# A change to a kernel

A Trainium2 kernel in raw Bass. Each change is traced through the code before it is run; then its result is given, and at the end why.

## The inputs

The reference program's inputs, by name, type and shape:

~~~text
x: float32 [4, 512, 512]
ctx_1024: float32 [4, 512, 256]
L0_xattn_in_proj_w: float32 [512, 256]
L0_xattn_conv_w: float32 [512, 4]
L0_xattn_conv_b: float32 [512]
L0_xattn_x_proj_w: float32 [48, 512]
L0_xattn_dt_proj_w: float32 [512, 16]
L0_xattn_dt_proj_b: float32 [512]
L0_xattn_A_log: float32 [512, 16]
L0_xattn_D: float32 [512]
L0_ffn_wa: float32 [512, 16]
L0_ffn_rg: float32 [16, 512, 256]
L0_ffn_rgb: float32 [16, 256]
L0_ffn_rw1: float32 [16, 512, 256]
L0_ffn_rb1: float32 [16, 256]
L0_ffn_rw2: float32 [16, 256, 512]
L0_ffn_rb2: float32 [16, 512]
L0_ffn_sg: float32 [2, 512, 256]
L0_ffn_sgb: float32 [2, 256]
L0_ffn_sw1: float32 [2, 512, 256]
L0_ffn_sb1: float32 [2, 256]
L0_ffn_sw2: float32 [2, 256, 512]
L0_ffn_sb2: float32 [2, 512]
~~~

## The kernel

This version passes the check below. Parts that the changes do not touch are left out, as marked.

~~~python
from contextlib import ExitStack
import concourse.bass as bass
from concourse import mybir
F32 = mybir.dt.float32
I32 = mybir.dt.int32
U32 = mybir.dt.uint32
ALU = mybir.AluOpType
ACT = mybir.ActivationFunctionType
AX_X = mybir.AxisListType.X
P = 128
BANK = 512
B, L, D = 4, 512, 512
DM, DI, DS, DR, DC = 256, 512, 16, 16, 4
E, SH, F, TOPK = 16, 2, 256, 2
T = B * L
NT = T // P
LT = L // P
EC = DI // P
KC = D // P
MC = DM // P
FC = F // P
STEPS = B * DS
NBLK = (T * TOPK + E * (P - 1)) // P
SLOTS = 3
RING = 4
XD = DR + 2 * DS
EPS = 1e-5
def kernel_body(nc, x, ctx_t, in_proj_t, conv_w, conv_b, x_proj_t, dt_proj_t, dt_b,
# ... lines 29 to 32 left out
    with ExitStack() as ctx:
        def sb(name, shape, dt=F32):
            return ctx.enter_context(nc.sbuf_tensor(name, shape, dt))
        def sem(name):
            return ctx.enter_context(nc.semaphore(name))
        ps = ctx.enter_context(nc.psum_tensor("ps", [P, 8, BANK], F32))
        r0 = sb("r0", [P, 10240])
        ru = sb("ru", [P, EC * T])
        rd = sb("rd", [P, EC * T])
        rt = sb("rt", [P, NT * DI])
        acc = sb("acc", [P, NT, DI])
        def view(region, start, *shape):
            n = 1
            for s in shape:
                n *= s
            v = region[:, start:start + n]
            if len(shape) == 2:
                v = v.rearrange("p (a b) -> p a b", b=shape[1])
            if len(shape) == 3:
                v = v.rearrange("p (a b c) -> p a b c", b=shape[1], c=shape[2])
            return v
# ... lines 54 to 56 left out
        delta = view(rd, 0, EC, T)
# ... lines 58 to 66 left out
        decay = view(r0, 0, 2, EC, L)
        state = view(r0, 4096, 2, EC, L)
        dbu_t = view(ru, 0, 2, LT, DI)
        MAC = LT - 1
        xb = (view(r0, 8192, LT, D), view(r0, 0, LT, D))
        xn = (view(r0, 6144, LT, D), view(r0, 2048, LT, D))
        gate = view(r0, 4096, EC, L)
        SIDE_BANK = (4, 5, 6, 7)
        xn_t = view(rd, 0, KC, T)
# ... lines 76 to 88 stand in the diff
        down_w = view(r0, SLOTS * KC * 2 * F, SLOTS, FC * D).rearrange("p s (c d) -> p s c d", c=FC)
        ident = sb("ident", [P, P])
        before = sb("before", [P, P])
# ... lines 92 to 98 left out
        nega = sb("nega", [P, EC, DS])
        bc = sb("bc", [P, NT, XD])
        bcol = sb("bcol", [P, 2, LT])
        wa_sb = sb("wa_sb", [P, KC, E])
# ... lines 103 to 109 stand in the diff
        shift = sb("shift", [P, 4])
        var_eps = sb("var_eps", [P, 4])
        stats2 = sb("stats2", [P, 4, 6])
# ... lines 113 to 124 left out
        pair = sb("pair", [P, TOPK, NT, 2])
        pad_i = sb("pad_i", [NBLK, P], I32)
        iota_i = sb("iota_i", [P, 48], I32)
        iota_f = sb("iota_f", [P, 48])
        tok_i = sb("tok_i", [P, NT], I32)
# ... lines 130 to 137 stand in the diff
        slot_base = sb("slot_base", [P, E])
        place = sb("place", [P, NT, E])
        picked = sb("picked", [P, TOPK, NT, E])
        slot_f = sb("slot_f", [P, TOPK, NT])
        slot = sb("slot", [P, TOPK, NT], U32)
        blk_cmp = sb("blk_cmp", [P, NBLK, E])
        blk_f = sb("blk_f", [P, NBLK])
        blk_e = sb("blk_e", [P, NBLK], I32)
        blk_new = sb("blk_new", [P, NBLK])
        blk_run = sb("blk_run", [P, NBLK])
        blk_load = sb("blk_load", [P, NBLK], I32)
        blk_slot = sb("blk_slot", [P, NBLK], I32)
        pair_r = sb("pair_r", [NBLK, P, 2])
        ids = sb("ids", [P, NBLK], U32)
        row_w = sb("row_w", [P, NBLK])
        names = """
        waits_passed loaded_first loaded_scan loaded_bias loaded_shared loaded_sdown id_zero
        ctx_0 ctx_1 ctx_2 ctx_3
# ... lines 156 to 174 stand in the diff
            return tensor[:, bass.ds(t, 1)].rearrange("p o n -> p (o n)")
        def since(eng, semaphore, count):
            if not (isinstance(count, int) and count <= 0):
                eng.wait_ge(semaphore, count)
        def wait_apart(eng, semaphore, count):
            eng.wait_ge(semaphore, count)
            eng.sem_inc(S["waits_passed"], 1)
        block = ctx.enter_context(nc.Block())
        ds = bass.ds
        @block.sync
        def _(sp):
            s = S
            sp.dma_start(inp_sb, in_proj_t).then_inc(s["loaded_first"], 16)
            sp.dma_start(convw_sb[:], conv_w).then_inc(s["loaded_first"], 16)
            sp.dma_start(convb_sb[:], conv_b).then_inc(s["loaded_first"], 16)
            for b in range(B):
                sp.dma_start(ctx_sb[:, :, b * L:(b + 1) * L], ctx_t[:, :, b * L:(b + 1) * L]).then_inc(s[f"ctx_{b}"], 16)
            sp.dma_start(xproj_sb[:], x_proj_t).then_inc(s["loaded_scan"], 16)
            sp.dma_start(dtproj_sb[:], dt_proj_t).then_inc(s["loaded_scan"], 16)
            sp.dma_start(dtb_sb[:], dt_b).then_inc(s["loaded_scan"], 16)
            sp.dma_start(dskip_sb[:], d_skip).then_inc(s["loaded_scan"], 16)
            sp.dma_start(nega[:], a_log).then_inc(s["loaded_scan"], 16)
            sp.dma_start(wa_sb[:], wa).then_inc(s["loaded_shared"], 16)
# ... lines 198 to 204 stand in the diff
            sp.dma_start(sup_sb, s_up).then_inc(s["loaded_shared"], 16)
            sp.wait_ge(s["mac_done"], MAC * STEPS)
            sp.dma_start(xb[1], x[1]).then_inc(s["x_odd"], 16)
            sp.dma_start(sdown_sb, s_down).then_inc(s["loaded_sdown"], 16)
            sp.dma_start(b1_all, r_b1.unsqueeze(0).to_broadcast([P, E, 2 * F])).then_inc(s["loaded_bias"], 16)
            for b in range(B):
# ... lines 211 to 223 left out
            def load(weights, r_weights, loaded, j, r):
# ... lines 225 to 227 left out
                sp.dma_start(weights[:, ds(slot_j, 1)], r_weights[ds(e, 1)], cond=new).then_inc(s[f"{loaded}_{r}"], 16)
# ... lines 229 to 232 left out
            def load_down(j, r):
                if not isinstance(j, int) or j >= SLOTS:
                    wait_apart(sp, s["o_ready"], j - SLOTS + 1)
                load(down_w, r_down, "down", j, r)
            load_up(0, 0)
            load_up(1, 1)
            load_up(2, 2)
            load_down(0, 0)
# ... lines 241 to 246 stand in the diff
            with sp.Fori(1, (NBLK - 2) // RING) as jj:
                for r in range(RING):
                    load_up(RING * jj + r + 2, (r + 2) % RING)
                    load_down(RING * jj + r, r)
            for j in range((NBLK - 2) // RING * RING, NBLK):
# ... lines 252 to 255 left out
        def _(pool):
            s = S
            pool.memset(ident[:], 0.0).then_inc(s["consts_zeroed"], 1)
# ... lines 259 to 261 left out
            pool.iota(pad_i[:], [[1, P]], base=T, channel_multiplier=0).then_inc(s["consts_zeroed"], 1)
# ... lines 263 to 272 left out
            pool.dma_start(xn_dram[T:T + P, :], no_rows).then_inc(s["pad_stored"], 16)
            pool.dma_start(out[T:T + P, :], no_rows).then_inc(s["pad_stored"], 16)
            pool.dma_start(pair_dram.rearrange("(j p) o -> j (p o)", p=P),
                           pair_r[:].rearrange("j p o -> j (p o)")).then_inc(s["id_zero"], 16)
            pool.tensor_copy(iota_f[:], iota_i[:]).then_inc(s["consts_made"], 1)
            pool.tensor_copy(tok_f[:], tok_i[:]).then_inc(s["consts_made"], 1)
            pool.wait_ge(s["loaded_scan"], 16 * 5)
            for ec in range(EC):
                pool.tensor_scalar(diag_d[:, ec], ident[:], dskip_sb[:, ec:ec + 1], 1.0, ALU.mult,
                                   ALU.mult).then_inc(s["diag_made"], 1)
            def less_lost(b):
# ... lines 284 to 286 left out
                pool.tensor_tensor(d, d, e_abs[:, b % 2], ALU.subtract).then_inc(s["relu_less"], 1)
            def delta_u(b):
                pool.wait_ge(s["delta_ready"], b + 1)
                pool.wait_ge(s["xd_ready"], b + 1)
                pool.wait_ge(s["dsk_ready"], LT * (b + 1))
                ub = u[:, :, b * L:(b + 1) * L]
                pool.tensor_tensor(ub, delta[:, :, b * L:(b + 1) * L], ub, ALU.mult).then_inc(s["du_made"], 1)
            less_lost(0)
            less_lost(1)
            delta_u(0)
            delta_u(1)
            def rstd_first(b):
                pool.wait_ge(s["ln1_var"], b + 1)
# ... lines 300 to 307 stand in the diff
            def turned_products(b, n, half):
                k = b * DS + n
                since(pool, s["dbu_ready"], EC * (k - 1))
                pool.tensor_copy(bcol[:, half], bc[:, b * LT:(b + 1) * LT, ds(n + DR, 1)].rearrange(
                    "p t o -> p (t o)")).then_inc(s["bcol_ready"], 1)
                wait_apart(pool, s["bcol_ready"], k + 1)
                for lt in range(LT):
                    pool.tensor_scalar(dbu_t[:, half, lt], du_t[:, b * LT + lt], bcol[:, half, lt:lt + 1],
                                       1.0, ALU.mult, ALU.mult).then_inc(s["dbut_ready"], 1)
            def add_product(b, n, half):
                k = b * DS + n
                wait_apart(pool, s["prod_made"], k + 1)
                since(pool, s["prod_added"], k)
                pool.tensor_tensor(acc[:, b * LT + MAC], acc[:, b * LT + MAC], prod[:, half], ALU.add).then_inc(s["prod_added"], 1)
            LAG = 3
            for b in range(B):
                for n in range(4):
                    turned_products(b, n, n % 2)
                    k = b * DS + n - LAG
                    if k >= 0:
                        add_product(k // DS, k % DS, k % 2)
                with pool.Fori(2, DS // 2) as nn:
                    for half in range(2):
                        turned_products(b, 2 * nn + half, half)
# ... lines 332 to 338 stand in the diff
                pool.wait_ge(s["ln2_var"], b + 1)
                pool.tensor_tensor(rstd2[:], var_eps2[:], minus_half[:], ALU.pow).then_inc(s["ln2_rstd"], 1)
            def base(b):
                for lt in range(LT):
                    t = b * LT + lt
                    pool.wait_ge(s["xn_ready"], t + 1)
                    pool.tensor_tensor(acc[:, t], acc[:, t], xn[b % 2][:, lt], ALU.add).then_inc(s["base_xn"], 1)
                    pool.wait_ge(s["base_xn"], t + 1)
                    pool.tensor_tensor(acc[:, t], acc[:, t], sb2_sb[:, 0], ALU.add).then_inc(s["base_ready"], 1)
# ... lines 348 to 355 left out
            pool.wait_ge(s["weights_ready"], TOPK)
            pool.wait_ge(s["id_zero"], 16)
            for k in range(TOPK):
                for t in range(NT):
                    pool.indirect_dma_start(out=pair_dram, out_offset=bass.IndirectOffsetOnAxis(slot[:, k, t:t + 1], 0),
                                            in_=pair[:, k, t, :], in_offset=None).then_inc(s["ids_stored"], 16)
# ... lines 362 to 365 left out
            pool.wait_ge(s["sh_ready"], SH * FC * B)
            def fetch(j):
                pool.indirect_dma_start(out=xg[:, j % RING], out_offset=None, in_=xn_dram,
                                        in_offset=bass.IndirectOffsetOnAxis(ids[:, j:j + 1], 0)).then_inc(
                                            s[f"xg_{j % RING}"], 16)
# ... lines 371 to 380 stand in the diff
            for j in range(NBLK):
                if j + RING < NBLK:
                    pool.wait_ge(s["xgt_ready"], j + 1)
                    fetch(j + RING)
                pool.wait_ge(s["y_ready"], j + 1)
                if j > 0:
                    pool.wait_ge(s["y_even" if j % 2 else "y_odd"], 16 * ((j + 1) // 2))
                pool.indirect_dma_start(out=out, out_offset=bass.IndirectOffsetOnAxis(ids[:, j:j + 1], 0),
                                        in_=y_sb[:, j % 2], in_offset=None, compute_op=ALU.add).then_inc(
                                            s["y_odd" if j % 2 else "y_even"], 16)
            pool.wait_ge(s["y_even"], 16 * ((NBLK + 1) // 2))
            pool.wait_ge(s["y_odd"], 16 * (NBLK // 2))
        @block.scalar
        def _(act):
            s = S
            act.wait_ge(s["loaded_scan"], 16 * 5)
            act.activation(nega[:], nega[:], ACT.Exp).then_inc(s["alog_exp"], 1)
            act.wait_ge(s["alog_exp"], 1)
            act.mul(nega[:], nega[:], -1.0).then_inc(s["nega_made"], 1)
            act.wait_ge(s["loaded_first"], 16 * 3)
            act.preload_act_table(ACT.Silu)
            def last_tap(i):
                act.wait_ge(s["proj_ready"], i + 1)
                since(act, s["u_ready"], i - 3)
                act.activation(conv[:, i % 4], ps[:, PROJ_BANK[i % 4]], ACT.Identity, bias=convb_sb[:, i % EC:i % EC + 1],
                               scale=convw_sb[:, i % EC, DC - 1:DC]).then_inc(s["conv_first"], 1)
# ... lines 407 to 438 left out
            def exponential(b):
# ... lines 440 to 446 left out
                act.activation(e_abs[:, b % 2], e_abs[:, b % 2], ACT.Exp, scale=-1.0).then_inc(s["exp_made"], 1)
            def logarithm(b):
                act.wait_ge(s["lost_made"], b + 1)
                act.activation(one_e[:, b % 2], one_e[:, b % 2], ACT.Ln).then_inc(s["ln_made"], 1)
            def copy_du(b):
                for lt in range(0, LT, 2):
                    t = b * LT + lt
                    act.wait_ge(s["dut_ready"], t + 1)
                    act.copy(du_t[:, t], ps[:, TURN_BANK[lt]]).then_inc(s["dut_copied_a"], 1)
# ... lines 456 to 469 left out
            copy_du(3)
            act.wait_ge(s["nega_made"], 1)
            act.wait_ge(s["delta_ready"], B)
# ... lines 473 to 479 stand in the diff
                since(act, s["prod_added"], k - 1)
                act.wait_ge(s["st_ready"], LT * (k + 1))
                act.activation(prod[:, half], ps[:, 4 + MAC], ACT.Copy,
                               scale=tile(bc, t)[:, ds(k % DS + DR + DS, 1)]).then_inc(s["prod_made"], 1)
# ... lines 484 to 493 left out
            def gates(b):
                act.wait_ge(s["ln1_ready"], b + 1)
                since(act, s["gt_ready"], LT * b)
                for ec in range(EC):
                    act.activation(gate[:, ec], xb[b % 2][:, ec], ACT.Silu, bias=shift[:, ec:ec + 1],
                                   scale=rstd[:, ec:ec + 1]).then_inc(s["gate_ready"], 1)
# ... lines 500 to 505 left out
            def gelu(i):
                q = i % (SH * FC)
                act.wait_ge(s["sh_ready"], i + 1)
                since(act, s["sy_ready"], i - 1)
                act.activation(sg[:, i % 2], ps[:, 2 * (i % 2)], ACT.Gelu,
                               bias=sbg_sb[:, q // FC, q % FC:q % FC + 1]).then_inc(s["sg_ready"], 1)
            def copy_logits(first, last):
# ... lines 513 to 527 stand in the diff
            gelu(0)
            gelu(1)
            turn_normed(1)
            gates(2)
            gelu(2)
            gelu(3)
            turn_normed(2)
            gates(3)
            copy_logits(0, B - 1)
            gelu(4)
            gelu(5)
            turn_normed(3)
            gelu(6)
# ... lines 541 to 555 stand in the diff
                act.copy(xg_t[:, half], ps[:, 4]).then_inc(s["xgt_copied"], 1)
            def hidden_gate(j, half):
                act.wait_ge(s["hb_ready"], j + 1)
                act.activation(hg[:, half], hb[:, half, 0:F], ACT.Gelu).then_inc(s["hg_ready"], 1)
            def turn_hidden(j, half):
# ... lines 561 to 570 stand in the diff
            turn_hidden(0, 0)
            turn_tokens(2, 0)
            hidden_gate(1, 1)
            turn_hidden(1, 1)
            turn_tokens(3, 1)
            block_result(0, 0, 0)
            for j in (2, 3):
                hidden_gate(j, j % 2)
                turn_hidden(j, j % 2)
                turn_tokens(j + 2, j % 2)
                block_result(j - 1, (j - 1) % 2, (j - 1) // 2)
            with act.Fori(2, (NBLK - 3) // 2) as jj:
                for half in range(2):
                    j = 2 * jj + half
                    hidden_gate(j, half)
                    turn_hidden(j, half)
                    turn_tokens(j + 2, half)
                    block_result(j - 1, 1 - half, jj - 1 if half == 0 else jj)
            for j in range(NBLK - 3, NBLK):
                hidden_gate(j, j % 2)
                turn_hidden(j, j % 2)
                if j + 2 < NBLK:
                    turn_tokens(j + 2, j % 2)
                block_result(j - 1, (j - 1) % 2, (j - 1) // 2)
            block_result(NBLK - 1, (NBLK - 1) % 2, (NBLK - 1) // 2)
        @block.vector
        def _(dve):
            s = S
            for i in range(NT):
                dve.wait_ge(s["conv_first"], i + 1)
                c, ec = conv[:, i % 4], i % EC
                for back in range(1, DC):
                    if back > 1:
                        dve.wait_ge(s["conv_tap"], (DC - 2) * i + back - 1)
                    dve.scalar_tensor_tensor(
                        out=c[:, back:L], in0=ps[:, PROJ_BANK[i % 4], 0:L - back],
                        scalar=convw_sb[:, ec, DC - 1 - back:DC - back], in1=c[:, back:L],
                        op0=ALU.mult, op1=ALU.add).then_inc(s["conv_done" if back == DC - 1 else "conv_tap"], 1)
            def one_and_lost(b):
# ... lines 610 to 612 left out
                dve.tensor_scalar(one_b, e_b, 1.0, None, ALU.add).then_inc(s["onep_made"], 1)
# ... lines 614 to 616 left out
            def less_lost(b):
# ... lines 618 to 620 left out
                dve.tensor_tensor(d, d, e_abs[:, b % 2], ALU.subtract).then_inc(s["relu_less_v"], 1)
            def add_logarithm(b):
                d = delta[:, :, b * L:(b + 1) * L]
                dve.wait_ge(s["ln_made"], b + 1)
                if b < 2:
                    dve.wait_ge(s["relu_less"], b + 1)
                else:
                    dve.wait_ge(s["relu_less_v"], b - 1)
                dve.tensor_tensor(d, one_e[:, b % 2], d, ALU.add).then_inc(s["delta_ready"], 1)
            def first_norm(b):
                dve.wait_ge(s["x_odd" if b % 2 else "x_even"], 16 * (b // 2 + 1))
                for ec in range(EC):
                    dve.bn_stats(stats[:, ec], xb[b % 2][:, ec]).then_inc(s["ln1_stat"], 1)
                dve.wait_ge(s["ln1_stat"], EC * (b + 1))
                for ec in range(EC):
                    dve.bn_aggr(meanvar[:, ec], stats[:, ec]).then_inc(s["ln1_aggr"], 1)
                dve.wait_ge(s["ln1_aggr"], EC * (b + 1))
                since(dve, s["gate_ready"], EC * b)
                dve.tensor_scalar(var_eps[:], meanvar[:, :, 1], EPS, None, ALU.add).then_inc(s["ln1_var"], 1)
                dve.wait_ge(s["ln1_rstd"], b + 1)
                dve.scalar_tensor_tensor(out=shift[:], in0=meanvar[:, :, 0], scalar=-1.0, in1=rstd[:],
                                         op0=ALU.mult, op1=ALU.mult).then_inc(s["ln1_ready"], 1)
            def copy_du(b):
                for lt in range(1, LT, 2):
                    t = b * LT + lt
                    dve.wait_ge(s["dut_ready"], t + 1)
                    dve.tensor_copy(du_t[:, t], ps[:, TURN_BANK[lt]]).then_inc(s["dut_copied_v"], 1)
            one_and_lost(0)
            one_and_lost(1)
            add_logarithm(0)
# ... lines 651 to 662 stand in the diff
            dve.wait_ge(s["bc_copied"], B)
# ... lines 664 to 674 stand in the diff
                    t = (k // DS) * LT + lt
                    dve.wait_ge(s["st_ready"], LT * k + lt + 1)
# ... lines 677 to 682 stand in the diff
            with dve.Fori(1, STEPS // 2) as kk:
                for half in range(2):
# ... lines 685 to 687 left out
            def gate_and_add(b, tiles):
                for lt in tiles:
                    t = b * LT + lt
                    dve.wait_ge(s["gt_ready"], t + 1)
                    dve.tensor_tensor(acc[:, t], ps[:, SIDE_BANK[lt]], acc[:, t], ALU.mult).then_inc(s["gated"], 1)
                    dve.wait_ge(s["gated"], t + 1)
                    dve.tensor_tensor(acc[:, t], acc[:, t], xb[b % 2][:, lt], ALU.add).then_inc(s["x1_ready"], 1)
                    dve.wait_ge(s["x1_ready"], t + 1)
                    dve.bn_stats(stats2[:, lt], acc[:, t]).then_inc(s["ln2_stat"], 1)
                    dve.wait_ge(s["ln2_stat"], t + 1)
                    dve.bn_aggr(meanvar2[:, lt], stats2[:, lt]).then_inc(s["ln2_aggr"], 1)
            def normed(b):
                dve.wait_ge(s["ln2_aggr"], LT * (b + 1))
                dve.tensor_scalar(var_eps2[:], meanvar2[:, :, 1], EPS, None, ALU.add).then_inc(s["ln2_var"], 1)
# ... lines 702 to 706 left out
                for lt in range(LT):
                    dve.tensor_scalar(xn[b % 2][:, lt], acc[:, b * LT + lt], meanvar2[:, lt, 0:1], rstd2[:, lt:lt + 1],
                                      ALU.subtract, ALU.mult).then_inc(s["xn_ready"], 1)
            def hidden_shared(i):
                q = i % (SH * FC)
                dve.wait_ge(s["sg_ready"], i + 1)
                since(dve, s["so_ready"], LT * (i // (SH * FC)))
                dve.scalar_tensor_tensor(out=sy_t[:, q], in0=ps[:, 2 * (i % 2) + 1],
                                         scalar=sb1_sb[:, q // FC, q % FC:q % FC + 1], in1=sg[:, i % 2],
                                         op0=ALU.add, op1=ALU.mult).then_inc(s["sy_ready"], 1)
            def add_shared(b):
                for lt in range(LT):
                    t = b * LT + lt
# ... lines 720 to 730 stand in the diff
                for t in range(NT):
                    dve.max(top[:, t], aff[:, t]).then_inc(s["top_made"], 1)
# ... lines 733 to 736 left out
                dve.tensor_copy(topf[:], topi[:, :, 0:TOPK]).then_inc(s["topf_made"], 1)
# ... lines 738 to 742 left out
                dve.wait_ge(s["hot_made"], TOPK)
                dve.tensor_tensor(member[:], hot[:, 0], hot[:, 1], ALU.add).then_inc(s["member_made"], 1)
            def weigh_pairs():
                dve.tensor_tensor(wsum[:], top[:, :, 0], top[:, :, 1], ALU.add).then_inc(s["wsum_made"], 1)
                dve.wait_ge(s["wsum_made"], 1)
                dve.reciprocal(wsum[:], wsum[:]).then_inc(s["wrec_made"], 1)
                dve.wait_ge(s["wrec_made"], 1)
# ... lines 750 to 761 stand in the diff
                dve.wait_ge(s["cnt_made"], 1)
                dve.tensor_tensor(full[:], cnt_blk[:].unsqueeze(2).to_broadcast([P, E, E]),
                                  iota_f[:, 0:E].unsqueeze(1).to_broadcast([P, E, E]), ALU.is_gt).then_inc(s["full_made"], 1)
                dve.wait_ge(s["full_made"], 1)
                dve.tensor_reduce(nblk[:], full[:], AX_X, ALU.add).then_inc(s["nblk_made"], 1)
                dve.wait_ge(s["nblk_made"], 1)
                dve.tensor_tensor_scan(blk_end[:], ones[:, 0:E], nblk[:], 0.0, ALU.mult, ALU.add).then_inc(s["end_made"], 1)
# ... lines 769 to 772 left out
                dve.scalar_tensor_tensor(out=place[:], in0=slot_base[:].unsqueeze(1).to_broadcast([P, NT, E]),
                                         scalar=float(P), in1=ps[:, SIDE_BANK[1], 0:NT * E].rearrange("p (t e) -> p t e", e=E),
                                         op0=ALU.mult, op1=ALU.add).then_inc(s["place_made"], 1)
                dve.wait_ge(s["place_made"], 1)
                for k in range(TOPK):
                    dve.tensor_tensor(picked[:, k], hot[:, k], place[:], ALU.mult).then_inc(s["picked_made"], 1)
                dve.wait_ge(s["picked_made"], TOPK)
                dve.tensor_reduce(slot_f[:], picked[:], AX_X, ALU.add).then_inc(s["slotf_made"], 1)
                dve.wait_ge(s["slotf_made"], 1)
                dve.tensor_copy(slot[:], slot_f[:]).then_inc(s["slots_ready"], 1)
                dve.tensor_tensor(blk_cmp[:], blk_end[:].unsqueeze(1).to_broadcast([P, NBLK, E]),
                                  iota_f[:, 0:NBLK].unsqueeze(2).to_broadcast([P, NBLK, E]), ALU.is_le).then_inc(s["blkc_made"], 1)
                dve.wait_ge(s["blkc_made"], 1)
                dve.tensor_reduce(blk_f[:], blk_cmp[:], AX_X, ALU.add).then_inc(s["blkf_made"], 1)
                dve.wait_ge(s["blkf_made"], 1)
                dve.tensor_scalar(blk_e[:], blk_f[:], float(E - 1), None, ALU.min).then_inc(s["blkm_made"], 1)
# ... lines 789 to 835 left out
            hidden_shared(10)
            hidden_shared(11)
# ... lines 838 to 848 stand in the diff
            add_shared(3)
            dve.wait_ge(s["blocks_ready"], 2)
            dve.wait_ge(s["loaded_bias"], 16)
            def hidden(j, half):
                e = dve.value_load(blk_e[0:1, ds(j, 1)], min_val=0, max_val=E - 1)
                dve.wait_ge(s["h_ready"], j + 1)
                dve.tensor_tensor(hb[:, half], ps[:, half], tile(b1_all, e), ALU.add).then_inc(s["hb_ready"], 1)
                since(dve, s["hyt_ready"], j - 1)
# ... lines 857 to 868 stand in the diff
            def project_in(b):
                pe.wait_ge(s[f"ctx_{b}"], 16)
                for ec in range(EC):
                    i = b * EC + ec
                    since(pe, s["conv_done"], i - 3)
# ... lines 874 to 877 left out
            def project_x(b):
# ... lines 879 to 884 left out
                for lt in range(LT):
# ... lines 886 to 890 left out
                    mm.then_inc(s["dsk_ready"], 1)
                    if lt == 1:
                        pe.wait_ge(s["xd_copied"], b + 1)
                        since(pe, s["bc_copied"], b)
                        for i in range(LT):
                            mm = pe.transpose(ps[:, 3, i * XD:(i + 1) * XD], x_dbl[0:XD, b, i * P:(i + 1) * P], ident[0:XD, 0:XD])
                        mm.then_inc(s["bc_ready"], 1)
            def project_dt(b):
                pe.wait_ge(s["xd_copied"], b + 1)
                for ec in range(EC):
                    since(pe, s["dt_read"], EC * (b - 1) + ec + 1)
# ... lines 902 to 908 stand in the diff
                for lt in range(LT):
                    t = b * LT + lt
                    since(pe, s["dut_copied_v" if lt % 2 else "dut_copied_a"], 2 * (b - 1) + lt // 2 + 1)
                    for ec in range(EC):
                        mm = pe.transpose(ps[:, TURN_BANK[lt], ec * P:(ec + 1) * P], u[:, ec, t * P:(t + 1) * P], ident[:])
                    mm.then_inc(s["dut_ready"], 1)
            pe.wait_ge(s["loaded_first"], 16 * 3)
            project_in(0)
            pe.wait_ge(s["loaded_scan"], 16 * 5)
# ... lines 918 to 932 left out
            pe.wait_ge(s["dut_copied_a"], NT // 2)
            pe.wait_ge(s["dut_copied_v"], NT // 2)
# ... lines 935 to 959 left out
            def turn_gates(b):
                pe.wait_ge(s["gate_ready"], EC * (b + 1))
                since(pe, s["xnt_copied"], LT * b)
                if b == B - 1:
                    pe.wait_ge(s["logits_copied"], 1)
                    pe.wait_ge(s["so_added"], LT)
# ... lines 966 to 982 left out
            def up_shared(i):
                b, q = i // (SH * FC), i % (SH * FC)
                e, fc = q // FC, q % FC
                pe.wait_ge(s["xnt_copied"], LT * (b + 1))
                since(pe, s["sy_ready"], i - 1)
                for part in range(2):
                    col = part * F + fc * P
                    for kc in range(KC):
# ... lines 991 to 998 stand in the diff
                    pe.wait_ge(s["loaded_sdown"], 16)
                    pe.wait_ge(s["xnt_copied"], LT * (B - 1))
                if b == 1:
                    pe.wait_ge(s["xnt_copied"], LT * B)
# ... lines 1003 to 1030 stand in the diff
                    mm = pe.matmul(ps[:, SIDE_BANK[0], 0:E], ones[:], member[:, t], start=(t == 0), stop=(t == NT - 1))
                mm.then_inc(s["count_ready"], 1)
                pe.matmul(ps[:, SIDE_BANK[1], 0:NT * E], before[:], member[:].rearrange("p t e -> p (t e)"), start=True, stop=False)
                for t in range(NT - 1):
# ... lines 1035 to 1041 stand in the diff
            turn_normed(0)
            up_shared(0)
            turn_gates(1)
            up_shared(1)
# ... lines 1046 to 1059 left out
            up_shared(7)
            down_shared(1)
            up_shared(8)
            up_shared(9)
            count_and_rank()
# ... lines 1065 to 1082 stand in the diff
            mm.then_inc(s["idst_ready"], 1)
            down_shared(3)
            pe.wait_ge(s["blocks_ready"], 2)
            pe.wait_ge(s["sy_ready"], SH * FC * B)
            pe.wait_ge(s["ids_ready"], 2)
            pe.wait_ge(s["so_added"], NT)
# ... lines 1089 to 1104 left out
            def turn_hidden(j, r):
                pe.wait_ge(s["hy_ready"], j + 1)
                since(pe, s["hyt_copied"], j - 1)
                for fc in range(FC):
                    mm = pe.transpose(ps[:, 2 + r % 2, fc * P:(fc + 1) * P], hy[:, r % 2, fc * P:(fc + 1) * P], ident[:])
                mm.then_inc(s["hyt_ready"], 1)
            def down(j, r, round_):
# ... lines 1112 to 1118 stand in the diff
                                   start=(fc == 0), stop=(fc == FC - 1))
                mm.then_inc(s["o_ready"], 1)
            def step(j, round_, r):
                up(j + 1, (r + 1) % RING, round_ + (r + 1) // RING)
# ... lines 1123 to 1187 left out
~~~

## The check

Each version is built for the chip and then run in the instruction-level simulator with its race detector on. The run must end, and the outputs must be finite and agree with the reference within bounds. A version can fail by a data race, a semaphore race, a deadlock, NaN or inf, wrong values, a read of memory that it has not written, or a refusal by the build. The simulator fills memory that was never written with NaN and refuses most reads of bytes that still belong to an earlier tile. The race detector takes semaphore waits and drains, with what follows from them, as order. Queue order serves between TensorE's matmuls and transposes, except in the row-tile case below; on another engine it does not order a compute instruction's write after an earlier compute instruction's read, whatever the distance. It also counts as data races, when nothing orders them, two engines on one PSUM bank and 32-partition quadrant, reads included; two matmuls from different row tiles of one tiling mode into one bank and quadrant; and two Pool instructions in which different Q7 cores both read or both write the same 16 partitions, the cores being counted from each operand's start partition. A wait on an engine's compute instruction covers its earlier compute instructions. Most reads of SBUF or PSUM bytes last written under another tensor's name are refused, padding included.

## Change 1, to the kernel above

~~~diff
--- before.py
+++ after.py
@@ -76,13 +76,14 @@
         sup_sb = view(ru, 4096, SH, KC * 2 * F).rearrange("p s (k f) -> p s k f", k=KC)
         sdown_sb = view(ru, 0, SH, FC * D).rearrange("p s (c d) -> p s c d", c=FC)
         sy_t = view(ru, 2048, SH * FC, L)
-        comb_t = view(r0, 9216, 2, 4, P)
         hb = view(rd, 0, 2, 2 * F)
         hg = view(rd, 1024, 2, F)
         hy = view(rd, 1536, 2, F)
         hy_t = view(rd, 2048, 2, F)
         y_sb = view(rd, 2560, 2, D)
+        yb = view(rd, 3584 + (RING + 2) * D, 2, D)
         b1_all = view(rt, 0, E, 2 * F)
+        b2_all = view(ru, 0, E, D)
         xg = view(rd, 3584, RING, D)
         xg_t = view(rd, 3584 + RING * D, 2, D)
         up_w = view(r0, 0, SLOTS, KC * 2 * F).rearrange("p s (k f) -> p s k f", k=KC)
@@ -103,7 +104,6 @@
         sbg_sb = sb("sbg_sb", [P, SH, FC])
         sb1_sb = sb("sb1_sb", [P, SH, FC])
         sb2_sb = sb("sb2_sb", [P, SH, D])
-        rb2_sb = sb("rb2_sb", [E, D])
         stats = sb("stats", [P, 4, 6])
         meanvar = sb("meanvar", [P, 4, 2])
         rstd = sb("rstd", [P, 4])
@@ -130,8 +130,6 @@
         tok_f = sb("tok_f", [P, NT])
         hot = sb("hot", [P, TOPK, NT, E])
         member = sb("member", [P, NT, E])
-        comb_parts = sb("comb_parts", [P, TOPK, NT, E])
-        comb = sb("comb", [P, NT, E])
         full = sb("full", [P, E, E])
         nblk = sb("nblk", [P, E])
         blk_end = sb("blk_end", [P, E])
@@ -156,19 +154,19 @@
         consts_zeroed consts_made diag_made alog_exp nega_made
         proj_ready conv_first conv_tap conv_done u_ready
         xd_ready xd_copied bc_ready bc_copied dt_ready dt_read abs_made exp_made onep_made lost_made
-        ln_made relu_less relu_less_v delta_ready du_made dut_ready dut_copied_a dut_copied_v dsk_ready dsk_copied
-        decay_ready bcol_ready dbut_ready dbu_ready state_ready st_ready mac_done prod_made prod_added
+        ln_made relu_less relu_less_v delta_ready du_made du_last dut_ready dut_copied_a dut_copied_v dsk_ready dsk_copied
+        decay_zeroed decay_ready bcol_ready dbut_ready dbu_ready state_ready st_ready mac_done prod_made prod_added
         x_even x_odd ln1_stat ln1_aggr ln1_var ln1_rstd ln1_ready gate_ready gt_ready gated x1_ready
         ln2_stat ln2_aggr ln2_var ln2_rstd xn_ready xnt_ready xnt_copied base_xn base_ready logits_ready
         xn_even_stored xn_odd_stored b2s_made
         logits_copied aff_ready top_made topi_made topf_made hot_made member_made rank_ready count_ready
         cnt_made full_made nblk_made end_made base_made place_made picked_made slotf_made slots_ready
-        wsum_made wrec_made weights_ready comb_part comb_ready combt_ready combt_copied
+        wsum_made wrec_made weights_ready
         blkc_made blkf_made blkm_made new_made run_made blocks_ready pair_made ids_stored ids_loaded idst_ready ids_ready
         base_stored pad_stored weights_moved
-        sh_ready sg_ready sy_ready so_ready so_added b2_ready b2_added
+        sh_ready sg_ready sy_ready so_ready so_added
         up_0 up_1 up_2 up_3 down_0 down_1 down_2 down_3 xg_0 xg_1 xg_2 xg_3 xgt_ready xgt_copied h_ready
-        hb_ready hg_ready hy_ready hyt_ready hyt_copied o_ready y_ready y_even y_odd
+        hb_ready hg_ready hy_ready hyt_ready hyt_copied o_ready yb_ready y_ready y_even y_odd
         """.split()
         S = {n: sem(n) for n in names}
         def tile(tensor, t):
@@ -198,7 +196,6 @@
             sp.dma_start(sbg_sb[:], s_bg).then_inc(s["loaded_shared"], 16)
             sp.dma_start(sb1_sb[:], s_b1).then_inc(s["loaded_shared"], 16)
             sp.dma_start(sb2_sb[:], s_b2.unsqueeze(0).to_broadcast([P, SH, D])).then_inc(s["loaded_shared"], 16)
-            sp.dma_start(rb2_sb[:], r_b2).then_inc(s["loaded_shared"], 16)
             sp.wait_ge(s["u_ready"], NT)
             sp.dma_start(xb[0], x[0]).then_inc(s["x_even"], 16)
             sp.wait_ge(s["dut_ready"], NT)
@@ -241,6 +238,10 @@
             sp.wait_ge(s["ids_stored"], 16 * TOPK * NT)
             sp.dma_start(pair_r[:].rearrange("j p o -> j (p o)"),
                          pair_dram.rearrange("(j p) o -> j (p o)", p=P)).then_inc(s["ids_loaded"], 16)
+            sp.wait_ge(s["sh_ready"], SH * FC * B)
+            sp.dma_start(b2_all[:, E // 2:E], r_b2[E // 2:E].unsqueeze(0).to_broadcast([P, E // 2, D])).then_inc(s["loaded_bias"], 16)
+            sp.wait_ge(s["so_ready"], NT)
+            sp.dma_start(b2_all[:, 0:E // 2], r_b2[0:E // 2].unsqueeze(0).to_broadcast([P, E // 2, D])).then_inc(s["loaded_bias"], 16)
             for j in range(1, RING):
                 load_up(j + 2, (j + 2) % RING)
                 load_down(j, j)
@@ -300,8 +301,7 @@
                 since(pool, s["gate_ready"], EC * b)
                 pool.tensor_tensor(rstd[:], var_eps[:], minus_half[:], ALU.pow).then_inc(s["ln1_rstd"], 1)
             rstd_first(0)
-            for b in range(2, B):
-                delta_u(b)
+            delta_u(2)
             pool.wait_ge(s["dut_copied_a"], NT // 2)
             pool.wait_ge(s["dut_copied_v"], NT // 2)
             pool.wait_ge(s["bc_copied"], B)
@@ -332,7 +332,7 @@
                         add_product(b, 2 * nn + half - LAG, 1 - half)
             for n in range(DS - LAG, DS):
                 add_product(B - 1, n, n % 2)
-            pool.wait_ge(s["loaded_shared"], 16 * 6)
+            pool.wait_ge(s["loaded_shared"], 16 * 5)
             pool.tensor_tensor(sb2_sb[:, 0], sb2_sb[:, 0], sb2_sb[:, 1], ALU.add).then_inc(s["b2s_made"], 1)
             pool.wait_ge(s["b2s_made"], 1)
             def rstd_second(b):
@@ -371,10 +371,7 @@
             for j in range(RING):
                 fetch(j)
             for t in range(NT):
-                if t < NT - LT:
-                    pool.wait_ge(s["b2_added"], t + 1)
-                else:
-                    pool.wait_ge(s["so_added"], t + 1)
+                pool.wait_ge(s["so_added"], t + 1)
                 pool.dma_start(out[t * P:(t + 1) * P, :], acc[:, t]).then_inc(s["base_stored"], 16)
             pool.wait_ge(s["ids_ready"], 2)
             pool.wait_ge(s["base_stored"], 16 * NT)
@@ -473,7 +470,7 @@
             def decays(k, half):
                 for ec in range(EC):
                     since(act, s["state_ready"], EC * (k - 2) + ec + 1)
-                    act.activation(decay[:, half, ec], delta[:, ec, ds((k // DS) * L, L)], ACT.Exp,
+                    act.activation(decay[:, half, ec, 1:L], delta[:, ec, ds((k // DS) * L + 1, L - 1)], ACT.Exp,
                                    scale=nega[:, ec, ds(k % DS, 1)]).then_inc(s["decay_ready"], 1)
             def product(k, half):
                 t = (k // DS) * LT + MAC
@@ -513,15 +510,10 @@
                 act.wait_ge(s["logits_ready"], LT * last)
                 act.copy(aff[:, LT * first:LT * last].rearrange("p t e -> p (t e)"),
                          ps[:, SIDE_BANK[0], LT * first * E:LT * last * E]).then_inc(s["logits_copied"], 1)
-            def turn_weights(r):
-                act.wait_ge(s["combt_ready"], r + 1)
-                if r >= 2:
-                    act.wait_ge(s["b2_ready"], LT * (r - 1))
-                act.copy(comb_t[0:E, r % 2].rearrange("p t n -> p (t n)"), ps[0:E, SIDE_BANK[r % 2]]).then_inc(s["combt_copied"], 1)
             act.preload_act_table(ACT.Silu)
             act.wait_ge(s["mac_done"], MAC * STEPS)
             act.wait_ge(s["prod_added"], STEPS)
-            act.wait_ge(s["loaded_shared"], 16 * 6)
+            act.wait_ge(s["loaded_shared"], 16 * 5)
             gates(0)
             turn_normed(0)
             gates(1)
@@ -541,15 +533,8 @@
             copy_logits(B - 1, B)
             act.wait_ge(s["logits_copied"], 2)
             act.activation(aff[:], aff[:], ACT.Sigmoid).then_inc(s["aff_ready"], 1)
-            for i in range(7, 13):
+            for i in range(7, 16):
                 gelu(i)
-            turn_weights(0)
-            turn_weights(1)
-            gelu(13)
-            turn_weights(2)
-            gelu(14)
-            turn_weights(3)
-            gelu(15)
             def turn_tokens(j, half):
                 act.wait_ge(s["xgt_ready"], j + 1)
                 since(act, s["h_ready"], j - 1)
@@ -561,10 +546,10 @@
                 act.wait_ge(s["hyt_ready"], j + 1)
                 act.copy(hy_t[:, half], ps[:, 2 + half, 0:F]).then_inc(s["hyt_copied"], 1)
             def block_result(j, half, pair):
-                act.wait_ge(s["o_ready"], j + 1)
+                act.wait_ge(s["yb_ready"], j + 1)
                 if not (isinstance(pair, int) and pair <= 0):
                     wait_apart(act, s["y_odd" if half else "y_even"], 16 * pair)
-                act.activation(y_sb[:, half], ps[:, 6 + half], ACT.Copy, scale=row_w[:, ds(j, 1)]).then_inc(s["y_ready"], 1)
+                act.activation(y_sb[:, half], yb[:, half], ACT.Copy, scale=row_w[:, ds(j, 1)]).then_inc(s["y_ready"], 1)
             turn_tokens(0, 0)
             turn_tokens(1, 1)
             hidden_gate(0, 0)
@@ -651,12 +636,15 @@
             one_and_lost(2)
             less_lost(2)
             add_logarithm(1)
-            first_norm(0)
             one_and_lost(3)
             less_lost(3)
+            first_norm(0)
             add_logarithm(2)
             copy_du(0)
             add_logarithm(3)
+            dve.wait_ge(s["delta_ready"], B)
+            dve.tensor_tensor(u[:, :, (B - 1) * L:T], delta[:, :, (B - 1) * L:T], u[:, :, (B - 1) * L:T],
+                              ALU.mult).then_inc(s["du_last"], 1)
             copy_du(1)
             copy_du(2)
             copy_du(3)
@@ -664,11 +652,13 @@
             dve.wait_ge(s["dsk_copied"], NT)
             def scans(k, half):
                 since(dve, s["st_ready"], LT * (k - 1))
-                for ec in range(EC):
-                    dve.wait_ge(s["decay_ready"], EC * k + ec + 1)
-                    dve.wait_ge(s["dbu_ready"], EC * k + ec + 1)
-                    dve.tensor_tensor_scan(state[:, half, ec], decay[:, half, ec], ps[:, ec], 0.0, ALU.mult,
-                                           ALU.add).then_inc(s["state_ready"], 1)
+                for ec in range(0, EC, 2):
+                    dve.wait_ge(s["decay_ready"], EC * k + ec + 2)
+                    dve.wait_ge(s["dbu_ready"], EC * k + ec + 2)
+                    dve.tensor_tensor_scan(state[:, half, ec:ec + 2].rearrange("p e l -> p (e l)"),
+                                           decay[:, half, ec:ec + 2].rearrange("p e l -> p (e l)"),
+                                           ps[:, ec:ec + 2].rearrange("p e l -> p (e l)"), 0.0, ALU.mult,
+                                           ALU.add).then_inc(s["state_ready"], 2)
             def sums(k):
                 since(dve, s["mac_done"], MAC * k)
                 for lt in range(MAC):
@@ -677,6 +667,9 @@
                     dve.scalar_tensor_tensor(
                         out=tile(acc, t), in0=ps[:, 4 + lt], scalar=tile(bc, t)[:, ds(k % DS + DR + DS, 1)],
                         in1=tile(acc, t), op0=ALU.mult, op1=ALU.add).then_inc(s["mac_done"], 1)
+            for half in range(2):
+                dve.memset(decay[:, half, :, 0:1], 0.0).then_inc(s["decay_zeroed"], 1)
+            dve.wait_ge(s["decay_zeroed"], 2)
             scans(0, 0)
             scans(1, 1)
             sums(0)
@@ -720,11 +713,6 @@
                     dve.wait_ge(s["so_ready"], t + 1)
                     dve.wait_ge(s["base_ready"], t + 1)
                     dve.tensor_tensor(acc[:, t], ps[:, 6 + lt % 2], acc[:, t], ALU.add).then_inc(s["so_added"], 1)
-            def add_biases(b):
-                for lt in range(LT):
-                    t = b * LT + lt
-                    dve.wait_ge(s["b2_ready"], t + 1)
-                    dve.tensor_tensor(acc[:, t], ps[:, 6 + lt % 2], acc[:, t], ALU.add).then_inc(s["b2_added"], 1)
             def pick_experts():
                 dve.wait_ge(s["consts_made"], 7)
                 dve.wait_ge(s["aff_ready"], 1)
@@ -750,12 +738,6 @@
                 dve.tensor_copy(pair[:, :, :, 0], tok_f[:].unsqueeze(1).to_broadcast([P, TOPK, NT])).then_inc(s["pair_made"], 1)
                 for k in range(TOPK):
                     dve.tensor_tensor(pair[:, k, :, 1], top[:, :, k], wsum[:], ALU.mult).then_inc(s["weights_ready"], 1)
-                dve.wait_ge(s["weights_ready"], TOPK)
-                for k in range(TOPK):
-                    dve.tensor_tensor(comb_parts[:, k], hot[:, k], pair[:, k, :, 1].unsqueeze(2).to_broadcast([P, NT, E]),
-                                      ALU.mult).then_inc(s["comb_part"], 1)
-                dve.wait_ge(s["comb_part"], TOPK)
-                dve.tensor_tensor(comb[:], comb_parts[:, 0], comb_parts[:, 1], ALU.add).then_inc(s["comb_ready"], 1)
             def place_pairs():
                 dve.wait_ge(s["count_ready"], 1)
                 dve.tensor_scalar(cnt_blk[:], ps[:, SIDE_BANK[0], 0:E], 1.0 / P, None, ALU.mult).then_inc(s["cnt_made"], 1)
@@ -838,11 +820,8 @@
             add_shared(2)
             hidden_shared(12)
             hidden_shared(13)
-            add_biases(0)
             hidden_shared(14)
-            add_biases(1)
             hidden_shared(15)
-            add_biases(2)
             dve.wait_ge(s["idst_ready"], 1)
             dve.tensor_copy(ids[:], ps[:, SIDE_BANK[0], 0:NBLK]).then_inc(s["ids_ready"], 1)
             dve.tensor_copy(row_w[:], ps[:, SIDE_BANK[0], NBLK:2 * NBLK]).then_inc(s["ids_ready"], 1)
@@ -857,12 +836,24 @@
                 dve.wait_ge(s["hg_ready"], j + 1)
                 dve.wait_ge(s["hb_ready"], j + 1)
                 dve.tensor_tensor(hy[:, half], hg[:, half], hb[:, half, F:2 * F], ALU.mult).then_inc(s["hy_ready"], 1)
+            def add_bias(j, half):
+                e = dve.value_load(blk_e[0:1, ds(j, 1)], min_val=0, max_val=E - 1)
+                since(dve, s["y_ready"], j - 1)
+                dve.wait_ge(s["o_ready"], j + 1)
+                dve.tensor_tensor(yb[:, half], ps[:, 6 + half], tile(b2_all, e), ALU.add).then_inc(s["yb_ready"], 1)
             hidden(0, 0)
             hidden(1, 1)
-            with dve.Fori(1, NBLK // 2) as jj:
+            dve.wait_ge(s["loaded_bias"], 16 * 3)
+            for j in (2, 3):
+                hidden(j, j % 2)
+                add_bias(j - 2, j % 2)
+            with dve.Fori(2, NBLK // 2) as jj:
                 for half in range(2):
                     hidden(2 * jj + half, half)
+                    add_bias(2 * jj + half - 2, half)
             hidden(NBLK - 1, (NBLK - 1) % 2)
+            for j in range(NBLK - 3, NBLK):
+                add_bias(j, j % 2)
         @block.tensor
         def _(pe):
             s = S
@@ -902,7 +893,10 @@
                     pe.matmul(ps[:, DT_BANK[ec]], dtproj_sb[:, ec * P:(ec + 1) * P], x_dbl[0:DR, b],
                               start=True, stop=True).then_inc(s["dt_ready"], 1)
             def turn_du(b):
-                pe.wait_ge(s["du_made"], b + 1)
+                if b < B - 1:
+                    pe.wait_ge(s["du_made"], b + 1)
+                else:
+                    pe.wait_ge(s["du_last"], 1)
                 if b == 0:
                     pe.wait_ge(s["dsk_copied"], NT)
                     pe.wait_ge(s["bc_copied"], B)
@@ -991,8 +985,6 @@
                         mm = pe.matmul(ps[:, 2 * (i % 2) + part], sup_sb[:, e, kc, col:col + P], xn_t[:, kc, b * L:(b + 1) * L],
                                        start=(kc == 0), stop=(kc == KC - 1))
                 mm.then_inc(s["sh_ready"], 1)
-            def bias_product(t, first):
-                return pe.matmul(ps[:, 6 + t % 2], comb_t[0:E, t // LT % 2, t % LT], rb2_sb[:], start=first, stop=True)
             def down_shared(b):
                 pe.wait_ge(s["sy_ready"], SH * FC * (b + 1))
                 if b == 0:
@@ -1003,28 +995,10 @@
                 for lt in range(LT):
                     t = b * LT + lt
                     since(pe, s["so_added"], t - 1)
-                    if b == B - 1:
-                        pe.wait_ge(s["b2_added"], LT * (B - 1))
                     for q in range(SH * FC):
                         mm = pe.matmul(ps[:, 6 + lt % 2], sy_t[:, q, lt * P:(lt + 1) * P], sdown_sb[:, q // FC, q % FC, :],
-                                       start=(q == 0), stop=(q == SH * FC - 1 and b < B - 1))
-                    if b == B - 1:
-                        mm = bias_product(t, False)
+                                       start=(q == 0), stop=(q == SH * FC - 1))
                     mm.then_inc(s["so_ready"], 1)
-            def turn_weights(r):
-                pe.wait_ge(s["comb_ready"], 1)
-                pe.wait_ge(s["place_made"], 1)
-                since(pe, s["combt_copied"], r - 1)
-                for i in range(LT):
-                    mm = pe.matmul(ps[0:E, SIDE_BANK[r % 2], i * P:(i + 1) * P], comb[:, LT * r + i], ident[:], start=True, stop=True)
-                mm.then_inc(s["combt_ready"], 1)
-            def biases(b):
-                pe.wait_ge(s["combt_copied"], b + 1)
-                pe.wait_ge(s["so_added"], LT * (B - 1))
-                for lt in range(LT):
-                    t = b * LT + lt
-                    since(pe, s["b2_added"], t - 1)
-                    bias_product(t, True).then_inc(s["b2_ready"], 1)
             def count_and_rank():
                 pe.wait_ge(s["member_made"], 1)
                 for t in range(NT):
@@ -1035,7 +1009,7 @@
                     mm = pe.matmul(ps[:, SIDE_BANK[1], (t + 1) * E:NT * E], ones[:],
                                    member[:, t:t + 1].to_broadcast([P, NT - 1 - t, E]), start=False, stop=(t == NT - 2))
                 mm.then_inc(s["rank_ready"], 1)
-            pe.wait_ge(s["loaded_shared"], 16 * 6)
+            pe.wait_ge(s["loaded_shared"], 16 * 5)
             pe.wait_ge(s["mac_done"], MAC * STEPS)
             pe.wait_ge(s["prod_made"], STEPS)
             turn_gates(0)
@@ -1065,18 +1039,9 @@
             up_shared(10)
             up_shared(11)
             down_shared(2)
-            up_shared(12)
-            turn_weights(0)
-            turn_weights(1)
-            up_shared(13)
-            biases(0)
-            turn_weights(2)
-            up_shared(14)
-            biases(1)
-            turn_weights(3)
-            up_shared(15)
-            biases(2)
-            pe.wait_ge(s["combt_copied"], B)
+            for i in range(12, 16):
+                up_shared(i)
+            pe.wait_ge(s["place_made"], 1)
             pe.wait_ge(s["ids_loaded"], 16)
             for o in range(2):
                 mm = pe.transpose(ps[:, SIDE_BANK[0], o * NBLK:(o + 1) * NBLK], pair_r[:, :, o], ident[0:NBLK, 0:NBLK])
@@ -1112,7 +1077,7 @@
                 slot_j = pe.value_load(blk_slot[0:1, ds(j, 1)], min_val=0, max_val=SLOTS - 1)
                 pe.wait_ge(s["hyt_copied"], j + 1)
                 pe.wait_ge(s[f"down_{r}"], 16 * (round_ + 1))
-                since(pe, s["y_ready"], j - 1)
+                since(pe, s["yb_ready"], j - 1)
                 for fc in range(FC):
                     mm = pe.matmul(ps[:, 6 + r % 2], hy_t[:, r % 2, fc * P:(fc + 1) * P],
                                    down_w[:, ds(slot_j, 1), fc, :].rearrange("p o d -> p (o d)"),
~~~

### Trace

1. Hunks in order.
   - Views: `comb_t` removed. `yb` added at rd 6656..7679. `b2_all` added at ru 0..8191.
   - Tiles: `rb2_sb`, `comb_parts` and `comb` removed.
   - Names: `du_last`, `decay_zeroed`, `yb_ready` added; the comb and b2 names removed.
   - SP: the `rb2_sb` load removed, so `loaded_shared` totals 16*5. Two `b2_all` loads added on `loaded_bias`.
   - Pool: `delta_u(3)` removed, and the output store waits only `so_added`.
   - ACT: `decays` writes columns 1..L-1, `turn_weights` removed, `block_result` reads `yb`.
   - DVE: `first_norm(0)` moved, `du_last` multiply added, scans paired over two PSUM banks, two decay memsets added, `add_biases` and comb work removed, `add_bias` added to the block loop.
   - PE: `turn_du(3)` waits `du_last`, bias products removed, `down` waits `yb_ready`.

2. Space in ru. `EC * T` = 4*2048 = 8192 and `b2_all` = 16*512 = 8192, so it fits. The upper half (4096..8191) covers `sup_sb`, and is loaded after `sp.wait_ge(s["sh_ready"], SH * FC * B)`, which is 16: every `up_shared` has finished. The lower half covers `sdown_sb` and `sy_t`, and is loaded after `so_ready` 16: every `down_shared` has read both. Closed.

3. Space in rd. `xg` takes 3584..5631, `xg_t` 5632..6655, `yb` 6656..7679, below 8192. The older tenant is `xn_t`, read by the shared matmuls. The first `yb` write waits `o_ready`, and PE issues the blocks after `up_shared(15)`. TensorE matmuls complete in program order, as the Trainium skill states on its TensorE page. Closed.

4. Does `du_last` overwrite `u` while PE still reads it? Pool's version waited `xd_ready` and `dsk_ready`; the DVE version waits `delta_ready` 4 only. That value needs `ln_made` 4, which rests on the data of `project_dt(3)`. `project_dt(3)` waits `xd_copied` 4, so `project_x(3)`, with its skip products, is issued before it on PE. A wait covers PE's earlier work, so those reads have ended. The middle lines of the ACT chain are left out, but the data dependence must pass through them. `turn_du(3)` then waits `du_last` 1, which DVE issues before the copies that wait for it. Closed.

5. Does moving `first_norm(0)` block? It waits `ln1_rstd` 1, which Pool gives after `delta_u(1)`, which needs `delta_ready` 2. `add_logarithm(1)` is ahead of it on DVE. `delta_u(2)` then needs `delta_ready` 3, which does not depend on Pool's later work. Closed.

6. The paired scan. Column 0 of each decay row is zeroed, so at element 512 the state becomes 0*state + dbu, a fresh start. ACT writes only `1:L`, and DVE waits `decay_zeroed` 2 before reading. `decay_ready` EC*k+2 and then EC*k+4 cover the pair; `dbu_ready` likewise. `state_ready` rises by 2, to 4(k+1), so ACT's thresholds EC*(k-2)+ec+1 are still met. The PSUM input of 1024 fp32 spans two banks as a read, and only one tensor input is in PSUM. Closed.

7. The loads on `loaded_bias`. SP issues `b1_all` with +16 after `mac_done`. Later come the `b2_all` upper half (+16, after `sh_ready` 16) and the lower half (+16, after `so_ready` 16). DVE waits `dve.wait_ge(s["loaded_bias"], 16)` after `add_shared(3)`, meant for `b1_all`, and later 16*3.
   - Can other increments meet the 16? No printed SP line waits on `loaded_bias` before either `b2_all` load goes out; `sh_ready` and `so_ready` come from PE. DVE's wait is the first printed wait on the semaphore.
   - `add_shared(3)` needs `so_ready` 16, by which SP may have issued both halves. Both `b2_all` loads can be in flight when DVE waits 16. If `b1_all` is in flight then too, some engines' +1 of `b1_all` together with some of `b2_all` reach 16 with `b1_all` incomplete.
   - The Trainium skill, on its DMA page, gives this hazard for two DMAs in flight on one semaphore: early completions of the later one fill the count, and completion is not FIFO per issuing engine.
   - The passing code keeps concurrent loads with separate waits apart: `ctx_0` to `ctx_3`, `x_even` and `x_odd`, `up_0` to `up_3`. In `loaded_scan`, where loads share a name, the wait is for the total. Here 16 is not the total of 48.
   - SP lines 211 to 223 and 229 to 232 are left out; a wait on `loaded_bias` there would close this. On the printed lines it is likely a semaphore race.

8. Block loop counts. NBLK = (4096+2032)//128 = 47. DVE: hidden 0, 1; then (2, bias 0), (3, bias 1); the Fori runs jj 2..22, hidden 4..45 and bias 2..43; then hidden 46 and bias 44, 45, 46. Halves agree: bias 44 uses 0, 45 uses 1, 46 uses 0. Each index occurs once.

9. Block loop order across engines. ACT runs `hidden_gate(1, 1)`, `turn_hidden(1, 1)`, `turn_tokens(3, 1)`, `block_result(0, 0, 0)`, then `hidden_gate(2, 0)`.
   - `block_result(0)` waits `yb_ready` 1, which is `add_bias(0)`.
   - DVE runs `hidden(2, 0)` before `add_bias(0, 0)`. `hidden(2)` holds `dve.wait_ge(s["hg_ready"], j + 1)`, that is 3.
   - The third `hg_ready` increment is `hidden_gate(2)`, behind `block_result(0)` on ACT.
   - So ACT waits for DVE's `add_bias(0)`, and DVE waits for ACT's `hidden_gate(2)`. Neither can move. Before the change `block_result(0)` waited only `o_ready` from PE, which broke no order. This is a deadlock on every schedule once the hidden stages of the first two blocks are done.

10. Removed waits. `loaded_shared` has five printed or implied loads and all three printed waits use 16*5. `b2_added` disappears with its waiters. Pool's store now waits `so_added`, the last write of `acc[:, t]`. PE's `place_made` wait is kept before SIDE_BANK[0] is rewritten. Closed.

11. Weighing. One fault stands, the ACT–DVE cycle of step 9, and one is likely, the shared count on `loaded_bias`. The cycle is certain, but the run reaches it only after the hidden stages of blocks 0 and 1. DVE's wait for 16 stands before `hidden(0, 0)`, and the `b2_all` increments may arrive around it, so if they are unordered a detector that reports as it runs meets the semaphore race first. The forecast is a semaphore race at the `loaded_bias` wait, with the deadlock as the next candidate if those increments are taken as ordered.

Verdict before the run: it fails with a semaphore race (chance of passing: 3 in 100).

### Result

The version deadlocked.

~~~text
DeadlockException: Deadlock detected!
simulate(): machine quiescent with 8 timeline(s) still parked — deadlock:
  Core 0: ACT waits for DVE, DVE waits for ACT.
  The program has branches, so an instruction said to be still to come may never run.
  Core 0: ACT is stuck at I-2925 (Activation, kernel.py:552): yb_ready (Sem237) is 0 and must be >= 1. DVE I-3868 (TensorTensor, kernel.py:843) would add 1, but comes 6 instructions after I-3856, where DVE is stuck; 6 more instructions would add to it.
  Core 0: DVE is stuck at I-3856 (EventSemaphore, just before kernel.py:838): hg_ready (Sem232) is 2 and must be >= 3. ACT I-2927 (Activation, kernel.py:544) would add 1, but comes 1 instruction after I-2925, where ACT is stuck; 6 more instructions would add to it.
  Core 0: PL is stuck at I-1940 (RegisterMove, just before kernel.py:385): y_ready (Sem238) is 0 and must be >= 1. ACT I-2925 (Activation, kernel.py:552) would add 1, but ACT is stuck at it; 8 more instructions would add to it.
  Core 0: SP is stuck at I-647 (EventSemaphore, just before kernel.py:222): o_ready (Sem236) is 1 and must be >= 2. PE I-5371 (Matmult, kernel.py:1082) would add 1, but comes 15 instructions after I-5336, where PE is stuck; 9 more instructions would add to it.
  Core 0: PE is stuck at I-5336 (EventSemaphore, just before kernel.py:1074): hy_ready (Sem233) is 2 and must be >= 3. DVE I-3857 (TensorTensor, kernel.py:838) would add 1, but comes 1 instruction after I-3856, where DVE is stuck; 4 more instru
~~~

## Trying a fix

Step 9's cycle: ACT holds at `yb_ready` 0 of 1, DVE at `hg_ready` 2 of 3. `add_bias(j - 1)` must precede `hidden(j + 1)`; PE's `o_ready` 1 shows block 0 ready. Step 7's partial `loaded_bias` count becomes the total.

~~~diff
--- before.py
+++ after.py
@@ -828,5 +828,5 @@
             add_shared(3)
             dve.wait_ge(s["blocks_ready"], 2)
-            dve.wait_ge(s["loaded_bias"], 16)
+            dve.wait_ge(s["loaded_bias"], 16 * 3)
             def hidden(j, half):
                 e = dve.value_load(blk_e[0:1, ds(j, 1)], min_val=0, max_val=E - 1)
@@ -844,14 +844,14 @@
             hidden(0, 0)
             hidden(1, 1)
-            dve.wait_ge(s["loaded_bias"], 16 * 3)
+            add_bias(0, 0)
             for j in (2, 3):
                 hidden(j, j % 2)
-                add_bias(j - 2, j % 2)
+                add_bias(j - 1, (j - 1) % 2)
             with dve.Fori(2, NBLK // 2) as jj:
                 for half in range(2):
                     hidden(2 * jj + half, half)
-                    add_bias(2 * jj + half - 2, half)
+                    add_bias(2 * jj + half - 1, 1 - half)
             hidden(NBLK - 1, (NBLK - 1) % 2)
-            for j in range(NBLK - 3, NBLK):
+            for j in range(NBLK - 2, NBLK):
                 add_bias(j, j % 2)
         @block.tensor
~~~

Each `add_bias(j - 1)` now precedes `hidden(j + 1)`, so `block_result(j - 1)` no longer waits behind `hidden_gate(j + 1)`. Biases run 0, then 1 and 2, 3 to 44 in the loop, then 45 and 46: 47 in all. Waiting for all 48 counts closes step 7. The left-out PE order is the remaining risk: `down(j - 1)` likely follows `turn_hidden(j)` throughout. Wrong values or a race hidden by the deadlock could still show; a pass is likely. Chance of passing: 83 in 100.

The patched version passed the check.

The run confirms that the cycle is gone and that the check reports no race in the patched version. Since the patch also changed the `loaded_bias` wait, the run does not show whether the race of step 7 stood behind the deadlock. It was not run on a chip. The patch cures the fault. "`add_bias(j - 1)` must precede `hidden(j + 1)`" holds only while ACT's order stands: by the printed lines, issuing `block_result` one block later on ACT would break the cycle too. PE's order of calls is left out: the deadlock message shows that `down(1)` comes after `turn_hidden(2)`, and for what it does not show the pass is the evidence. The bias of a block now follows `hidden` of the next block instead of the one after, and `hidden` of blocks 0 and 1 now waits for the `b2_all` loads. The `loaded_bias` hunk was not tested alone.

## Why change 1 failed

The deciding rule is an engine's in-order queue: a semaphore wait blocks everything behind it. The Trainium skill's PSUM page calls the ScalarE and VectorE queues strict FIFO, so a chip would hang too (not run). Before the change ACT's `block_result(j - 1)` waited for PE's `o_ready` and, in later blocks, for Pool's `y_odd` or `y_even`, so nothing that it needed stood on DVE behind the wait for `hidden_gate(j + 1)`.

The trace in hindsight. Step 9 found the cause exactly. Step 11 went wrong: it put the `loaded_bias` race first, and the run reported none. Step 9 had itself said "a deadlock on every schedule", while step 7 rested on SP lines that are left out, so the certain fault should have led.

The result shows DVE inside `hidden(2, 0)`, past both `dve.wait_ge(s["loaded_bias"], 16)` and the wait for `16 * 3`, with no race reported before the deadlock.

Step 7's rule still stands: loads in flight on one semaphore can fill a count of 16 together. They do so only where the later increments are ordered neither after that wait nor after the increments it counted. The detector reported no such race in this run. The patched version does not depend on this: DVE waits for the total, `16 * 3`, before `hidden(0, 0)`.

To carry over. When a new stage on one engine is put between two existing stages of a software pipeline, write out both engines' orders for the first trips, and check that no engine waits for a result its partner issues only after something behind that wait. A cycle found this way stops every run that reaches it; do not rank a race above it while lines that may order the race's increments are left out.
